# A change to a kernel

A Trainium2 kernel in Tile. Each change is traced through the code before it is run; then its result is given, and at the end why.

## The inputs

From the reference program:

~~~python
kernel_name = 'mk_conv_attn_hybrid_d2_conv_nchw256_68f6f3'
~~~

The reference program's inputs, by name, type and shape:

~~~text
x: float32 [2, 256, 64, 64]
L0_conv_W_in: float32 [256, 512]
L0_conv_conv_w: float32 [256, 4]
L0_conv_conv_b: float32 [256]
L0_conv_W_x: float32 [256, 48]
L0_conv_W_dt: float32 [16, 256]
L0_conv_b_dt: float32 [256]
L0_conv_A_log: float32 [256, 16]
L0_conv_D: float32 [256]
L0_conv_W_out: float32 [256, 256]
L1_attn_ln_gamma: float32 [256]
L1_attn_ln_beta: float32 [256]
L1_attn_f_in_proj_w: float32 [1024, 256]
L1_attn_f_conv_w: float32 [512, 1, 4]
L1_attn_f_conv_b: float32 [512]
L1_attn_f_x_proj_w: float32 [48, 512]
L1_attn_f_dt_proj_w: float32 [512, 16]
L1_attn_f_dt_proj_b: float32 [512]
L1_attn_f_A_log: float32 [512, 16]
L1_attn_f_D: float32 [512]
L1_attn_f_out_proj_w: float32 [256, 512]
L1_attn_b_in_proj_w: float32 [1024, 256]
L1_attn_b_conv_w: float32 [512, 1, 4]
L1_attn_b_conv_b: float32 [512]
L1_attn_b_x_proj_w: float32 [48, 512]
L1_attn_b_dt_proj_w: float32 [512, 16]
L1_attn_b_dt_proj_b: float32 [512]
L1_attn_b_A_log: float32 [512, 16]
L1_attn_b_D: float32 [512]
L1_attn_b_out_proj_w: float32 [256, 512]
L1_ffn_Wr: float32 [256, 8]
L1_ffn_br: float32 [8]
L1_ffn_W1: float32 [8, 256, 256]
L1_ffn_b1: float32 [8, 256]
L1_ffn_g1: float32 [8, 256]
L1_ffn_be1: float32 [8, 256]
L1_ffn_m1: float32 [8, 256]
L1_ffn_v1: float32 [8, 256]
L1_ffn_W2: float32 [8, 256, 256]
L1_ffn_b2: float32 [8, 256]
L1_ffn_g2: float32 [8, 256]
L1_ffn_be2: float32 [8, 256]
L1_ffn_m2: float32 [8, 256]
L1_ffn_v2: float32 [8, 256]
L1_ffn_Wo: float32 [8, 256, 256]
L1_ffn_bo: float32 [8, 256]
~~~

## The kernel

This version passes the check below. Parts that the changes do not touch are left out, as marked.

~~~python
from contextlib import ExitStack
import concourse.bass as bass
import concourse.tile as tile
from concourse import mybir
from concourse.masks import make_identity
from concourse._compat import with_exitstack
F32 = mybir.dt.float32
AF = mybir.ActivationFunctionType
ALU = mybir.AluOpType
AX = mybir.AxisListType
P = 128
NB, C, L = 2, 256, 4096
KC = C // P
T = 512
# ... lines 15 to 40 stand in the diff
    mean_w = const.tile([P, P], F32, name="mean_w")
    nc.vector.memset(mean_w, 1.0 / C)
    one_col = const.tile([P, 1], F32, name="one_col")
    nc.vector.memset(one_col, 1.0)
    eps5 = const.tile([P, 1], F32, name="eps5")
# ... lines 46 to 54 stand in the diff
    def centred(pool, psp, x, tag):
        n = x.shape[2]
        ps = psp.tile([P, T], F32, tag="ps", name=f"mean_{tag}")
        for k in range(KC):
            nc.tensor.matmul(ps[:, :n], mean_w, x[:, k, :], start=(k == 0), stop=(k == KC - 1))
        cen = pool.tile([P, KC, T], F32, tag="cen", name=f"cen_{tag}")
        nc.vector.tensor_tensor(
            cen, x, ps.rearrange("p (o t) -> p o t", o=1).to_broadcast([P, KC, T]), ALU.subtract
        )
        sq = pool.tile([P, KC, T], F32, tag="sq", name=f"sq_{tag}")
        nc.scalar.activation(sq, cen, AF.Square)
        var = psp.tile([P, T], F32, tag="ps", name=f"var_{tag}")
        for k in range(KC):
            nc.tensor.matmul(var, mean_w, sq[:, k, :], start=(k == 0), stop=(k == KC - 1))
        return cen, sq, var
    def over_channels(t):
        return t.rearrange("p (o t) -> p o t", o=1).to_broadcast([P, KC, T])
# ... lines 72 to 86 stand in the diff
        nc.vector.tensor_scalar(
            blk8, g16.rearrange("p (g o) -> p g o", o=1).to_broadcast([P, P // 8, 8]),
# ... lines 89 to 178 stand in the diff
                rhs = ck["nx"][:, k, ::-1] if job.flip else ck["nx"][:, k, :]
                nc.tensor.matmul(
                    ps, job.w["in"][:, k, m * P : (m + 1) * P], rhs,
# ... lines 182 to 340 stand in the diff
        ps_o = st.enter_context(tc.tile_pool(name="ps_o", bufs=1, space=PSUM))
        psp = st.enter_context(tc.tile_pool(name="psm", bufs=4, space=PSUM))
        wr = mw.tile([P, KC, E], F32, name="wr")
        nc.sync.dma_start(wr, a["Wr"].rearrange("(k p) e -> p k e", p=P))
        br = mw.tile([1, E], F32, name="br")
        nc.sync.dma_start(br, a["br"])
        bn = mw.tile([P, 2, 5, E, KC], F32, name="bn")
        nc.sync.dma_start(bn, a["bn"])
        bo = mw.tile([E, C], F32, name="bo")
        nc.sync.dma_start(bo, a["bo"])
        we = {}
        for e in range(E):
            for name in ("W1", "W2", "Wo"):
                we[name, e] = mw.tile([P, KC, C], F32, name=f"{name}_{e}")
                nc.sync.dma_start(we[name, e], a[name][e].rearrange("(k p) n -> p k n", p=P))
        nc.vector.tensor_scalar(wr, wr, 1.0 / NB, None, ALU.mult)
# ... lines 357 to 359 left out
        nc.vector.tensor_copy(
            sel, ident[:E, :E].rearrange("p (e o) -> p e o", o=1).to_broadcast([E, E, P])
# ... lines 362 to 365 left out
        of = mw.tile([P, 2, E, KC], F32, name="of")
        rsqrt(sc, bn[:, :, M_V], eps3)
        nc.vector.tensor_tensor(sc, sc, bn[:, :, M_G], ALU.mult)
        nc.vector.tensor_tensor(of, bn[:, :, M_B], bn[:, :, M_M], ALU.subtract)
        nc.vector.tensor_tensor(of, of, sc, ALU.mult)
        nc.vector.tensor_tensor(of, of, bn[:, :, M_BE], ALU.add)
        def tokens(i):
# ... lines 373 to 383 stand in the diff
                n = mk.tile([P, KC, T], F32, tag="n", name=f"n_{i}{b}", bufs=4)
                nc.vector.tensor_tensor(n, cen, over_channels(r), ALU.mult)
                xs.append(x)
                ns.append(n)
            return xs, ns
        def route(i, ns):
            q = T // P
            ps = psp.tile([P, q, E], F32, tag="ps", name=f"lg_{i}")
            for t in range(q):
                nc.tensor.matmul(ps[:, t, :], ones_row, br, start=True, stop=False)
                for b in range(NB):
                    for k in range(KC):
                        nc.tensor.matmul(
                            ps[:, t, :], ns[b][:, k, t * P : (t + 1) * P], wr[:, k, :],
                            start=False, stop=(b == NB - 1 and k == KC - 1),
                        )
            mx = mk.tile([P, q], F32, tag="mx", name=f"mx_{i}")
            nc.vector.tensor_reduce(mx, ps, AX.X, ALU.max)
            w = mk.tile([P, q, E], F32, tag="w", name=f"w_{i}")
            wide = [P, q, E]
            nc.vector.tensor_tensor(
                w, ps, mx.rearrange("p (q o) -> p q o", o=1).to_broadcast(wide), ALU.subtract
            )
            nc.scalar.activation(w, w, AF.Exp)
            sm = mk.tile([P, q], F32, tag="sm", name=f"sm_{i}")
            nc.vector.tensor_reduce(sm, w, AX.X, ALU.add)
            nc.vector.reciprocal(sm, sm)
            nc.vector.tensor_tensor(
                w, w, sm.rearrange("p (q o) -> p q o", o=1).to_broadcast(wide), ALU.mult
            )
            pt = psp.tile([P, T], F32, tag="ps", name=f"wt_{i}")
            for t in range(q):
                nc.tensor.transpose(pt[:E, t * P : (t + 1) * P], w[:, t, :], ident)
# ... lines 417 to 419 left out
        def layer(x, w, l, e, tag):
            h = mk.tile([P, KC, T], F32, tag=f"h{l}", name=f"h{l}_{tag}")
            for m in range(KC):
                ps = psp.tile([P, T], F32, tag="ps", name=f"hp{l}_{tag}_{m}")
# ... lines 424 to 428 left out
                nc.scalar.activation(
                    h[:, m, :], ps, AF.Relu,
                    bias=of[:, l, e, m : m + 1], scale=sc[:, l, e, m : m + 1],
                )
            return h
        def prepare(i):
            xs, ns = tokens(i)
            return xs, ns, route(i, ns)
        ready = prepare(0)
        for i in range(NCH):
            xs, ns, wt = ready
# ... lines 440 to 445 left out
            for e in range(E):
                wps = psp.tile([P, T], F32, tag="ps", name=f"wb_{i}_{e}")
                nc.tensor.matmul(wps, sel[:, e, :], wt, start=True, stop=True)
                wb = mk.tile([P, T], F32, tag="wb", name=f"wbs_{i}_{e}")
                nc.vector.tensor_copy(wb, wps)
                h1 = [layer(ns[b], we["W1", e], 0, e, f"{i}_{e}_{b}") for b in range(NB)]
                h2 = [layer(h1[b], we["W2", e], 1, e, f"{i}_{e}_{b}") for b in range(NB)]
                for b in range(NB):
                    nc.vector.tensor_tensor(h2[b], h2[b], over_channels(wb), ALU.mult)
# ... lines 455 to 460 left out
                if e == E // 2 and i + 1 < NCH:
                    ready = prepare(i + 1)
            for b in range(NB):
                o = mk.tile([P, KC, T], F32, tag="o", name=f"o_{i}{b}")
                nc.vector.tensor_tensor(o, y[:, b], xs[b], ALU.add)
# ... lines 466 to 468 left out
def kernel(**inputs):
    import numpy as np
    import concourse.bacc as bacc
    from concourse.bass_utils import run_bass_kernel_spmd
    g = {k: np.asarray(v) for k, v in inputs.items()}
    def parts(v):
        v = v.reshape(-1, P, *v.shape[1:])
        return np.ascontiguousarray(np.swapaxes(v, 0, 1))
# ... lines 477 to 492 stand in the diff
        [parts(g["L1_attn_ln_gamma"]), parts(g["L1_attn_ln_beta"])], axis=1
    )
    ffn = {k[7:]: v for k, v in g.items() if k.startswith("L1_ffn_")}
    for k in ("Wr", "W1", "W2", "Wo", "bo"):
        arrays[k] = ffn[k]
    arrays["br"] = ffn["br"].reshape(1, E)
    bn = np.stack([np.stack([ffn[f"{n}{l}"] for n in ("b", "g", "be", "m", "v")]) for l in (1, 2)])
    arrays["bn"] = bn.reshape(2, 5, E, KC, P).transpose(4, 0, 1, 2, 3)
    arrays = {f"in_{k}": np.ascontiguousarray(v) for k, v in arrays.items()}
    nc = bacc.Bacc("TRN2", target_bir_lowering=False, num_devices=1)
    aps = {
        k[3:]: nc.dram_tensor(k, v.shape, mybir.dt.from_np(v.dtype), kind="ExternalInput").ap()
        for k, v in arrays.items()
    }
    out = nc.dram_tensor("out_0", (NB, C, L), F32, kind="ExternalOutput").ap()
    with tile.TileContext(nc) as tc:
        hybrid_kernel(tc, aps, out)
    r = run_bass_kernel_spmd(nc, [arrays], core_ids=[0])
    return r.results[0]["out_0"].reshape(g["x"].shape)
~~~

## The check

Each version is built for the chip and then run in the instruction-level simulator with its race detector on. The run must end, and the outputs must be finite and agree with the reference within bounds. A version can fail by a data race, a semaphore race, a deadlock, NaN or inf, wrong values, a read of memory that it has not written, or a refusal by the build. The simulator fills memory that was never written with NaN and refuses most reads of bytes that still belong to an earlier tile. Tile gives a tile its slot at its first write; tiles of one tag take their slots in the order in which the code first writes them, while other ready work may be reordered; a deadlock over slots is found when the kernel is built.

## Change 1, to the kernel above

~~~diff
--- before.py
+++ after.py
@@ -15,26 +15,37 @@
 NCH = L // T
 NS = 16
 DTR = 16
-XW = DTR + 2 * NS
+QN = NS // 2
 E = 8
 V_CW, V_CB, V_DB, V_D, V_A = 0, 4, 5, 6, 7
 NV = V_A + NS
 M_B, M_G, M_BE, M_M, M_V = range(5)
 class Scan:
-    def __init__(self, params, din, batch, layer, flip):
+    def __init__(self, params, w, din, batch, layer, flip):
         self.params, self.din, self.nj = params, din, din // P
         self.batch, self.layer, self.flip = batch, layer, flip
-        self.w = {}
+        self.w = w
     def cols(self, c):
         c = NCH - 1 - c if self.flip else c
         return slice(c * T, (c + 1) * T)
+class Slots:
+    def __init__(self):
+        self.at = {}
+    def put(self, slot, queue, fn):
+        self.at.setdefault((slot, queue), []).append(fn)
+    def run(self, slot, queue):
+        for fn in self.at.pop((slot, queue), []):
+            fn()
+    def drain(self, upto):
+        for slot in range(upto):
+            for queue in ("sp", "pe", "act", "dve", "pool"):
+                self.run(slot, queue)
 @with_exitstack
 def hybrid_kernel(ctx: ExitStack, tc: tile.TileContext, a: dict, out: bass.AP):
     nc = tc.nc
     PSUM = bass.MemoryType.PSUM
     DRAM = bass.MemoryType.DRAM
     const = ctx.enter_context(tc.tile_pool(name="const", bufs=1))
-    resid = ctx.enter_context(tc.tile_pool(name="resid", bufs=1))
     drp = ctx.enter_context(tc.tile_pool(name="drp", bufs=1, space=DRAM))
     ident = const.tile([P, P], F32, name="ident")
     make_identity(nc, ident)
@@ -46,9 +57,8 @@
     nc.vector.memset(eps5, 1e-5)
     eps10 = const.tile([P, 1], F32, name="eps10")
     nc.vector.memset(eps10, 1e-10)
-    xres = resid.tile([P, KC, L], F32, name="xres")
-    t_dram = drp.tile([P, KC, L], F32, name="t_dram")
-    n2_dram = drp.tile([P, NCH, KC, T], F32, name="n2_dram")
+    t_dram = [drp.tile([P, KC, L], F32, name=f"t_dram{b}") for b in range(NB)]
+    n2_dram = [drp.tile([P, NCH, KC, T], F32, name=f"n2_dram{b}") for b in range(NB)]
     def rsqrt(dst, src, eps, scale=1.0):
         nc.scalar.activation(dst, src, AF.Ln, bias=eps, scale=scale)
         nc.scalar.activation(dst, dst, AF.Exp, scale=-0.5)
@@ -72,15 +82,18 @@
     with ExitStack() as st:
         wp = st.enter_context(tc.tile_pool(name="wp", bufs=1))
         wk = st.enter_context(tc.tile_pool(name="wk", bufs=1))
-        wk2 = st.enter_context(tc.tile_pool(name="wk2", bufs=2))
-        lnp = st.enter_context(tc.tile_pool(name="lnp", bufs=1))
-        bcp = st.enter_context(tc.tile_pool(name="bcp", bufs=3))
+        bcp = st.enter_context(tc.tile_pool(name="bcp", bufs=4))
         bcd = st.enter_context(tc.tile_pool(name="bcd", bufs=2, space=DRAM))
-        hp = st.enter_context(tc.tile_pool(name="hp", bufs=3))
+        bqp = st.enter_context(tc.tile_pool(name="bqp", bufs=6))
         ps_y = st.enter_context(tc.tile_pool(name="ps_y", bufs=1, space=PSUM))
-        psp = st.enter_context(tc.tile_pool(name="psp", bufs=4, space=PSUM))
+        ps_d = st.enter_context(tc.tile_pool(name="ps_d", bufs=2, space=PSUM))
+        psp = st.enter_context(tc.tile_pool(name="psp", bufs=2, space=PSUM))
         lngb = const.tile([P, 2, KC], F32, name="lngb")
         nc.sync.dma_start(lngb, a["ln_gb"])
+        one_row = const.tile([P, 1], F32, name="one_row")
+        nc.sync.dma_start(one_row, a["one_row"])
+        half = const.tile([P, P], F32, name="half")
+        nc.vector.tensor_scalar(half, ident, 0.5, None, ALU.mult)
         blk8 = const.tile([P, P // 8, 8], F32, name="blk8")
         g16 = const.tile([P, P // 8], F32, name="g16")
         nc.vector.tensor_reduce(g16, ident.rearrange("p (g k) -> p g k", k=8), AX.X, ALU.add)
@@ -89,90 +102,141 @@
             1.0 / 8, None, ALU.mult,
         )
         blk8 = blk8.rearrange("p g k -> p (g k)")
-        def load_weights(job, tag):
+        def load_weights(job, tag, sl):
             nj, w = job.nj, job.w
-            w["in"] = wp.tile([P, KC, 2 * job.din], F32, tag="w_in", name=f"w_in_{tag}")
-            nc.sync.dma_start(w["in"], job.params["W_in"].rearrange("(k p) n -> p k n", p=P))
-            vec = wp.tile([P, nj, NV], F32, tag="vec", name=f"vec_{tag}", bufs=2)
-            nc.sync.dma_start(vec, job.params["vec"])
-            w["x"] = wp.tile([P, nj, XW], F32, tag="w_x", name=f"w_x_{tag}")
-            nc.sync.dma_start(w["x"], job.params["W_x"].rearrange("(j p) n -> p j n", p=P))
-            w["dt"] = wp.tile([DTR, job.din], F32, tag="w_dt", name=f"w_dt_{tag}")
-            nc.sync.dma_start(w["dt"], job.params["W_dt"])
-            w["out"] = wp.tile([P, nj, C], F32, tag="w_out", name=f"w_out_{tag}", bufs=2)
-            nc.sync.dma_start(w["out"], job.params["W_out"].rearrange("(j p) n -> p j n", p=P))
-            w["conv"] = wp.tile([P, nj, 4, P], F32, tag="w_conv", name=f"w_conv_{tag}")
-            w["d"] = wp.tile([P, nj, P], F32, tag="w_d", name=f"w_d_{tag}", bufs=2)
+            def load():
+                vec = wp.tile([P, nj, NV], F32, tag="vec", name=f"vec_{tag}", bufs=2)
+                nc.sync.dma_start(vec, job.params["vec"])
+                w["vec"] = vec
+                w["in"] = wp.tile([P, KC, 2 * job.din], F32, tag="w_in", name=f"w_in_{tag}")
+                nc.sync.dma_start(w["in"], job.params["W_in"].rearrange("(k p) n -> p k n", p=P))
+                w["x"] = wp.tile([P, nj, P], F32, tag="w_x", name=f"w_x_{tag}")
+                nc.sync.dma_start(w["x"], job.params["W_x"].rearrange("(j p) n -> p j n", p=P))
+                w["dt"] = wp.tile([P, job.din], F32, tag="w_dt", name=f"w_dt_{tag}")
+                nc.sync.dma_start(w["dt"], job.params["W_dt"])
+                w["out"] = wp.tile([P, nj, C], F32, tag="w_out", name=f"w_out_{tag}", bufs=2)
+                nc.sync.dma_start(
+                    w["out"], job.params["W_out"].rearrange("(j p) n -> p j n", p=P)
+                )
+            def small():
+                w["cb"] = wp.tile([P, nj], F32, tag="w_cb", name=f"w_cb_{tag}", bufs=2)
+                nc.scalar.mul(w["cb"], w["vec"][:, :, V_CB], 0.5)
+                w["a"] = wp.tile([P, nj, NS], F32, tag="w_a", name=f"w_a_{tag}", bufs=2)
+                nc.scalar.activation(w["a"], w["vec"][:, :, V_A:], AF.Exp)
+                nc.scalar.mul(w["a"], w["a"], -1.0)
+                w["conv"] = wp.tile([P, nj, 4, P], F32, tag="w_conv", name=f"w_conv_{tag}")
+                w["d"] = wp.tile([P, nj, P], F32, tag="w_d", name=f"w_d_{tag}", bufs=2)
+            def diagonals(j):
+                for k in range(4):
+                    nc.scalar.mul(w["conv"][:, j, k, :], half, w["vec"][:, j, V_CW + k : V_CW + k + 1])
+                nc.scalar.mul(w["d"][:, j, :], ident, w["vec"][:, j, V_D : V_D + 1])
+            sl.put(0, "sp", load)
+            sl.put(1, "act", small)
             for j in range(nj):
-                for k in range(4):
-                    nc.gpsimd.tensor_scalar(
-                        w["conv"][:, j, k, :], ident,
-                        vec[:, j, V_CW + k : V_CW + k + 1], 0.5, ALU.mult, ALU.mult,
-                    )
-                nc.gpsimd.tensor_scalar(
-                    w["d"][:, j, :], ident, vec[:, j, V_D : V_D + 1], 1.0, ALU.mult, ALU.mult
-                )
-            w["cb"] = wp.tile([P, nj], F32, tag="w_cb", name=f"w_cb_{tag}", bufs=2)
-            nc.vector.tensor_scalar(w["cb"], vec[:, :, V_CB], 0.5, None, ALU.mult)
-            w["a"] = wp.tile([P, nj, NS], F32, tag="w_a", name=f"w_a_{tag}", bufs=2)
-            nc.scalar.activation(w["a"], vec[:, :, V_A:], AF.Exp)
-            nc.vector.tensor_scalar(w["a"], w["a"], -1.0, None, ALU.mult)
-            w["vec"] = vec
-            job.h = wp.tile([P, NS, nj], F32, tag="h_state", name=f"h_state_{tag}", bufs=2)
-            job.xs = wk.tile([P, nj, T + 3], F32, tag="xs", name=f"xs_{tag}")
+                sl.put(1 + j, "act", lambda j=j: diagonals(j))
+        def start_job(job, tag):
+            job.h = wp.tile([P, NS, job.nj], F32, tag="h_state", name=f"h_state_{tag}", bufs=2)
+            job.xs = wk.tile([P, job.nj, T + 3], F32, tag="xs", name=f"xs_{tag}")
             nc.vector.memset(job.xs[:, :, 0:3], 0.0)
-        def group_norm(job, tag):
-            src = a["x"][job.batch].rearrange("(k p) l -> p k l", p=P)
-            st6 = lnp.tile([P, KC, NCH, nc.vector.BN_STATS_DIM], F32, tag="st6", name=f"st6_{tag}")
-            for c in range(NCH):
-                s = slice(c * T, (c + 1) * T)
-                nc.sync.dma_start(xres[:, :, s], src[:, :, s])
-                for k in range(KC):
-                    nc.vector.bn_stats(st6[:, k, c, :], xres[:, k, s])
-            mv = lnp.tile([P, KC, 2], F32, tag="mv", name=f"mv_{tag}")
+        def stats_of(b):
+            st6 = wp.tile([P, KC, NCH, nc.vector.BN_STATS_DIM], F32, tag="st6", name=f"st6_{b}")
+            return st6
+        def group_norm(st6, jobs_of, tag):
+            mv = wk.tile([P, KC, 2], F32, tag="mv", name=f"mv_{tag}")
             for k in range(KC):
                 nc.vector.bn_aggr(mv[:, k, :], st6[:, k, :, :].rearrange("p c s -> p (c s)"))
             mean, var = mv[:, :, 0], mv[:, :, 1]
             ps = psp.tile([P, T], F32, tag="ps", name=f"gm_{tag}")
             nc.tensor.matmul(ps[:, :KC], blk8, mean, start=True, stop=True)
-            dm = lnp.tile([P, KC], F32, tag="dm", name=f"dm_{tag}")
+            dm = wk.tile([P, KC], F32, tag="dm", name=f"dm_{tag}")
             nc.vector.tensor_tensor(dm, mean, ps[:, :KC], ALU.subtract)
             nc.vector.tensor_tensor(dm, dm, dm, ALU.mult)
             nc.vector.tensor_tensor(dm, dm, var, ALU.add)
             ps2 = psp.tile([P, T], F32, tag="ps", name=f"gv_{tag}")
             nc.tensor.matmul(ps2[:, :KC], blk8, dm, start=True, stop=True)
-            job.gs = wp.tile([P, KC], F32, tag="gn_s", name=f"gn_s_{tag}")
-            rsqrt(job.gs, ps2[:, :KC], eps5)
-            job.gb = wp.tile([P, KC], F32, tag="gn_b", name=f"gn_b_{tag}")
-            nc.vector.scalar_tensor_tensor(job.gb, ps[:, :KC], -1.0, job.gs, ALU.mult, ALU.mult)
-        def normed(job, c, tag):
+            gs = wp.tile([P, KC], F32, tag="gn_s", name=f"gn_s_{tag}", bufs=2)
+            rsqrt(gs, ps2[:, :KC], eps5)
+            gb = wp.tile([P, KC], F32, tag="gn_b", name=f"gn_b_{tag}", bufs=2)
+            nc.vector.scalar_tensor_tensor(gb, ps[:, :KC], -1.0, gs, ALU.mult, ALU.mult)
+            jobs_of.gs, jobs_of.gb = gs, gb
+        l0 = dict(W_in=a["l0_W_in"], W_x=a["l0_W_x"], W_dt=a["l0_W_dt"], W_out=a["l0_W_out"], vec=a["l0_vec"])
+        lf, lb = (
+            {k: a[f"{d}_{k}"] for k in ("W_in", "W_x", "W_dt", "W_out", "vec")} for d in "fb"
+        )
+        kinds = [(l0, {}, 256, 0, False), (lf, {}, 512, 1, False), (lb, {}, 512, 1, True)]
+        jobs = [Scan(p, w, d, b, layer, flip) for p, w, d, layer, flip in kinds for b in range(NB)]
+        steps = [(job, c) for job in jobs for c in range(NCH)]
+        cks = [{} for _ in steps]
+        tags = [f"{n}_{c}" for n in range(len(jobs)) for c in range(NCH)]
+        def norm(i, s0, sl):
+            (job, c), ck, tag = steps[i], cks[i], tags[i]
             s = job.cols(c)
-            nx = wk2.tile([P, KC, T], F32, tag="nx", name=f"nx_{tag}", bufs=3)
+            b = job.batch
+            def alloc():
+                ck["nx"] = wk.tile([P, KC, T], F32, tag="nx", name=f"nx_{tag}", bufs=2)
+            if job.flip:
+                def load():
+                    alloc()
+                    nc.sync.dma_start(ck["nx"], n2_dram[b][:, NCH - 1 - c, :, :])
+                sl.put(s0, "sp", load)
+                return
+            def load_x():
+                alloc()
+                ck["x"] = wk.tile([P, KC, T], F32, tag="x", name=f"x_{tag}")
+                src = t_dram[b] if job.layer else a["x"][b].rearrange("(k p) l -> p k l", p=P)
+                nc.sync.dma_start(ck["x"], src[:, :, s])
+            sl.put(max(s0 - 4, 0), "sp", load_x)
             if job.layer == 0:
+                def scale():
+                    for k in range(KC):
+                        nc.scalar.activation(
+                            ck["nx"][:, k, :], ck["x"][:, k, :], AF.Identity,
+                            bias=job.gb[:, k : k + 1], scale=job.gs[:, k : k + 1],
+                        )
+                sl.put(s0, "act", scale)
+                return
+            def mean():
+                ck["ps"] = psp.tile([P, T], F32, tag="ps", name=f"mean_{tag}")
                 for k in range(KC):
-                    nc.vector.tensor_scalar(
-                        nx[:, k, :], xres[:, k, s],
-                        job.gs[:, k : k + 1], job.gb[:, k : k + 1], ALU.mult, ALU.add,
-                    )
-            elif job.flip:
-                nc.sync.dma_start(nx, n2_dram[:, NCH - 1 - c, :, :])
-            else:
-                x = xres[:, :, s]
-                cen, n1, var = centred(lnp, psp, x, tag)
-                r1 = lnp.tile([P, T], F32, tag="r1", name=f"r1_{tag}")
-                rsqrt(r1, var, eps5)
-                r2 = lnp.tile([P, T], F32, tag="r2", name=f"r2_{tag}")
-                rsqrt(r2, var, eps10, scale=1.0 + 1e-5)
-                nc.vector.tensor_tensor(n1, cen, over_channels(r1), ALU.mult)
-                nc.gpsimd.tensor_tensor(x, x, n1, ALU.add)
-                nc.vector.tensor_tensor(cen, cen, over_channels(r2), ALU.mult)
+                    nc.tensor.matmul(
+                        ck["ps"], mean_w, ck["x"][:, k, :], start=(k == 0), stop=(k == KC - 1)
+                    )
+            def centre():
+                ck["cen"] = wk.tile([P, KC, T], F32, tag="cen", name=f"cen_{tag}")
+                nc.vector.tensor_tensor(ck["cen"], ck["x"], over_channels(ck["ps"]), ALU.subtract)
+            def square():
+                ck["n1"] = wk.tile([P, KC, T], F32, tag="n1", name=f"n1_{tag}")
+                nc.scalar.activation(ck["n1"], ck["cen"], AF.Square)
+            def variance():
+                ck["var"] = psp.tile([P, T], F32, tag="ps", name=f"var_{tag}")
+                for k in range(KC):
+                    nc.tensor.matmul(
+                        ck["var"], mean_w, ck["n1"][:, k, :], start=(k == 0), stop=(k == KC - 1)
+                    )
+            def roots():
+                ck["r1"] = psp.tile([P, T], F32, tag="ps", name=f"r1_{tag}")
+                rsqrt(ck["r1"], ck["var"], eps5)
+                rsqrt(ck["var"], ck["var"], eps10, scale=1.0 + 1e-5)
+            def divide():
+                nc.vector.tensor_tensor(ck["n1"], ck["cen"], over_channels(ck["r1"]), ALU.mult)
+                nc.vector.tensor_tensor(ck["cen"], ck["cen"], over_channels(ck["var"]), ALU.mult)
+            def add():
+                nc.gpsimd.tensor_tensor(ck["x"], ck["x"], ck["n1"], ALU.add)
+            def affine():
                 for k in range(KC):
                     nc.scalar.activation(
-                        nx[:, k, :], cen[:, k, :], AF.Identity,
+                        ck["nx"][:, k, :], ck["cen"][:, k, :], AF.Identity,
                         bias=lngb[:, 1, k : k + 1], scale=lngb[:, 0, k : k + 1],
                     )
-                nc.sync.dma_start(n2_dram[:, c, :, :], nx)
-            return nx
+            def store():
+                nc.sync.dma_start(n2_dram[b][:, c, :, :], ck["nx"])
+                nc.sync.dma_start(t_dram[b][:, :, s], ck["x"])
+            for d, queue, fn in (
+                (0, "pe", mean), (1, "dve", centre), (1, "act", square), (2, "pe", variance),
+                (3, "act", roots), (4, "dve", divide), (4, "pool", add), (5, "act", affine),
+                (6, "sp", store),
+            ):
+                sl.put(s0 + d, queue, fn)
         def in_proj(job, ck, m, name):
             ps = psp.tile([P, T], F32, tag="ps", name=name)
             for k in range(KC):
@@ -182,159 +246,351 @@
                     start=(k == 0), stop=(k == KC - 1),
                 )
             return ps
-        def gate(job, ck, tag):
-            ck["sz"] = wk.tile([P, job.nj, T], F32, tag="sz", name=f"sz_{tag}")
-            for j in range(job.nj):
-                ps = in_proj(job, ck, job.nj + j, f"z_{tag}_{j}")
-                th = wk2.tile([P, T], F32, tag="th", name=f"thz_{tag}_{j}")
-                nc.scalar.activation(th, ps, AF.Tanh, scale=0.5)
-                nc.vector.scalar_tensor_tensor(
-                    ck["sz"][:, j, :], th, 1.0, ps, ALU.add, ALU.mult
+        def pair_tile(ck, key, j, tag, bufs):
+            if j % 2 == 0:
+                ck[key, j // 2] = wk.tile([P, 2, T], F32, tag=key, name=f"{key}_{tag}_{j}", bufs=bufs)
+            return ck[key, j // 2][:, j % 2, :]
+        def prepare(i, s0, sl, rate=1):
+            (job, c), ck, tag = steps[i], cks[i], tags[i]
+            nj, w = job.nj, job.w
+            def xs(j):
+                ps = {}
+                def pe():
+                    ps[0] = in_proj(job, ck, j, f"xs_{tag}_{j}")
+                def act():
+                    if j == 0 and c:
+                        nc.scalar.copy(job.xs[:, :, 0:3], job.xs[:, :, T : T + 3])
+                    nc.scalar.copy(job.xs[:, j, 3:], ps[0])
+                return pe, act, None
+            def conv(j):
+                v = {}
+                def pe():
+                    v["ps"] = psp.tile([P, T], F32, tag="ps", name=f"conv_{tag}_{j}")
+                    for k in range(4):
+                        nc.tensor.matmul(
+                            v["ps"], w["conv"][:, j, k, :], job.xs[:, j, k : k + T],
+                            start=(k == 0), stop=(k == 3),
+                        )
+                def act():
+                    if j == 0:
+                        nc.scalar.preload_act_table_set("exp_and_others")
+                    v["th"] = wk.tile([P, T], F32, tag="th", name=f"thx_{tag}_{j}", bufs=3)
+                    nc.scalar.activation(v["th"], v["ps"], AF.Tanh, bias=w["cb"][:, j : j + 1])
+                    nc.scalar.activation(v["th"], v["th"], AF.Identity, bias=one_col)
+                def dve():
+                    xc = pair_tile(ck, "xc", j, tag, 3)
+                    nc.vector.scalar_tensor_tensor(
+                        xc, v["ps"], w["cb"][:, j : j + 1], v["th"], ALU.add, ALU.mult
+                    )
+                return pe, act, dve
+            def x_proj():
+                v = {}
+                def pe():
+                    v["ps"] = psp.tile([P, T], F32, tag="ps", name=f"dbc_{tag}")
+                    for j in range(nj):
+                        nc.tensor.matmul(
+                            v["ps"], w["x"][:, j, :], ck["xc", j // 2][:, j % 2, :],
+                            start=(j == 0), stop=(j == nj - 1),
+                        )
+                def act():
+                    ck["dbc"] = wk.tile([P, T], F32, tag="dbc", name=f"dbc_{tag}")
+                    nc.scalar.activation(ck["dbc"], v["ps"], AF.Identity, bias=one_row)
+                    ck["bc"] = bcd.tile([2, NS, T], F32, tag="bc", name=f"bcd_{tag}")
+                    nc.sync.dma_start(
+                        ck["bc"].rearrange("h s t -> (h s) t"), ck["dbc"][DTR + 1 : DTR + 1 + 2 * NS, :]
+                    )
+                return pe, act, None
+            def softplus(j):
+                v = {}
+                def pe():
+                    v["ps"] = psp.tile([P, T], F32, tag="ps", name=f"dt_{tag}_{j}")
+                    nc.tensor.matmul(
+                        v["ps"], w["dt"][:, j * P : (j + 1) * P], ck["dbc"], start=True, stop=True
+                    )
+                def act():
+                    if j == 0:
+                        nc.scalar.preload_act_table_set("natural_log_exp_and_others")
+                    v["th"] = wk.tile([P, T], F32, tag="th", name=f"sp_{tag}_{j}", bufs=3)
+                    nc.scalar.activation(v["th"], v["ps"], AF.Abs)
+                    nc.scalar.activation(v["th"], v["th"], AF.Exp, scale=-1.0)
+                    nc.scalar.activation(v["th"], v["th"], AF.Ln, bias=one_col)
+                def dve():
+                    dt = pair_tile(ck, "dt", j, tag, 3)
+                    nc.vector.scalar_tensor_tensor(dt, v["ps"], 0.0, v["th"], ALU.max, ALU.add)
+                    if j % 2:
+                        ck["dt_done", j // 2] = True
+                return pe, act, dve
+            def gate(j):
+                v = {}
+                def pe():
+                    v["ps"] = in_proj(job, ck, nj + j, f"z_{tag}_{j}")
+                def act():
+                    if j == 0:
+                        nc.scalar.preload_act_table_set("exp_and_others")
+                    v["th"] = wk.tile([P, T], F32, tag="th", name=f"thz_{tag}_{j}", bufs=3)
+                    nc.scalar.activation(v["th"], v["ps"], AF.Tanh, scale=0.5)
+                def dve():
+                    sz = pair_tile(ck, "sz", j, tag, 4)
+                    nc.vector.scalar_tensor_tensor(sz, v["th"], 1.0, v["ps"], ALU.add, ALU.mult)
+                return pe, act, dve
+            def put(s, fns):
+                for d, queue, fn in zip(range(3), ("pe", "act", "dve"), fns):
+                    if fn is not None:
+                        sl.put(s + d, queue, fn)
+            if c == 0:
+                if "in" not in w:
+                    load_weights(job, tag, sl)
+                    s0 = max(s0, 4)
+                sl.put(s0, "act", lambda: start_job(job, tag))
+            if nj == 2 or rate == 2:
+                order = [f(j) for f in (xs, conv) for j in range(nj)]
+            else:
+                order = [xs(0), xs(1), conv(0), xs(2), conv(1), xs(3), conv(2), conv(3)]
+            for n, fns in enumerate(order):
+                put(s0 + n // rate, fns)
+            s0 += len(order) // rate
+            put(s0 + 2, x_proj())
+            s0 += 4
+            for j in range(nj):
+                put(s0 + j // rate, softplus(j))
+            s0 += nj // rate
+            if i + 1 < len(steps):
+                norm(i + 1, s0, sl)
+                s0 += 5 if steps[i + 1][0].layer and not steps[i + 1][0].flip else 1
+            for j in range(nj):
+                put(s0 + j, gate(j))
+            return s0 + nj + 2
+        quads = [
+            (i, jp, n) for i, (job, _) in enumerate(steps) for jp in range(job.nj // 2) for n in range(QN)
+        ]
+        nq = len(quads)
+        bq, bt, ct, da, y = {}, {}, {}, {}, {}
+        loads, wanted = [], []
+        def load_bc(g, h, store):
+            i, _, n = quads[g]
+            t = bcp.tile([P, 2, T], F32, tag=f"bc{h}", name=f"bc{h}_{g}")
+            nc.sync.dma_start(t, cks[i]["bc"][h, 2 * n : 2 * n + 2, :].partition_broadcast(P))
+            store[g] = t
+        def want(h, *gs):
+            loads.extend((h, g) for g in gs if g < nq)
+        def flush():
+            while loads and "bc" in cks[quads[loads[0][1]][0]]:
+                h, g = loads.pop(0)
+                load_bc(g, h, ct if h else bt)
+        def want_b(*gs):
+            wanted.extend(g for g in gs if g < nq)
+            while wanted and wanted[0] in bt and ("dt_done", quads[wanted[0]][1]) in cks[quads[wanted[0]][0]]:
+                emit_b(wanted.pop(0))
+        def emit_b(g):
+            i, jp, n = quads[g]
+            ck = cks[i]
+            if n == 0:
+                ck["xdt", jp] = wk.tile([P, 2, T], F32, tag="xdt", name=f"xdt_{g}", bufs=2)
+                nc.gpsimd.tensor_tensor(ck["xdt", jp], ck["dt", jp], ck["xc", jp], ALU.mult)
+            bq[g] = bqp.tile([P, 2, 2, T], F32, tag="bq", name=f"bq_{g}")
+            nc.gpsimd.tensor_tensor(
+                bq[g],
+                ck["xdt", jp].rearrange("p (o j) t -> p o j t", o=1).to_broadcast([P, 2, 2, T]),
+                bt.pop(g).rearrange("p s (o t) -> p s o t", o=1).to_broadcast([P, 2, 2, T]),
+                ALU.mult,
+            )
+        def emit_decay(g, s):
+            if g >= nq or ("dt_done", quads[g][1]) not in cks[quads[g][0]]:
+                return
+            i, jp, n = quads[g]
+            da[g, s] = ps_d.tile([P, 2, T], F32, tag="da", name=f"da_{g}_{s}")
+            for j in range(2):
+                nc.scalar.activation(
+                    da[g, s][:, j, :], cks[i]["dt", jp][:, j, :], AF.Exp,
+                    scale=steps[i][0].w["a"][:, 2 * jp + j, 2 * n + s : 2 * n + s + 1],
                 )
-                yield
-        def proj(job, c, ck, tag):
-            nj, w = job.nj, job.w
-            if c == 0:
-                load_weights(job, tag)
-                if job.layer == 0:
-                    group_norm(job, tag)
-                yield
-            w = job.w
-            ck["nx"] = normed(job, c, tag)
-            yield
-            if c:
-                nc.gpsimd.tensor_copy(job.xs[:, :, 0:3], job.xs[:, :, T : T + 3])
-            for j in range(nj):
-                ps = in_proj(job, ck, j, f"xs_{tag}_{j}")
-                nc.scalar.copy(job.xs[:, j, 3:], ps)
-                yield
-            ck["xc"] = wk.tile([P, nj, T], F32, tag="xc", name=f"xc_{tag}")
-            xc = ck["xc"]
-            for j in range(nj):
-                ps = psp.tile([P, T], F32, tag="ps", name=f"conv_{tag}_{j}")
-                for k in range(4):
+        def emit_scan(g, s):
+            i, jp, n = quads[g]
+            job, c = steps[i]
+            d = da[g, s]
+            for j in range(2):
+                b = bq[g][:, s, j, :]
+                nc.vector.tensor_tensor_scan(
+                    d[:, j, :] if n % 2 else b, d[:, j, :], b,
+                    job.h[:, 2 * n + s, 2 * jp + j : 2 * jp + j + 1] if c else 0.0,
+                    ALU.mult, ALU.add,
+                )
+        def emit_times_c(g, s):
+            i, jp, n = quads[g]
+            job, _ = steps[i]
+            d = da.pop((g, s))
+            nc.vector.tensor_tensor(
+                bq[g][:, s, :, :], d, ct[g][:, s : s + 1, :].to_broadcast([P, 2, T]), ALU.mult
+            )
+            nc.vector.tensor_copy(job.h[:, 2 * n + s, 2 * jp : 2 * jp + 2], d[:, :, T - 1])
+        def emit_carry(g):
+            i, jp, n = quads[g]
+            job, _ = steps[i]
+            nc.scalar.copy(
+                job.h[:, 2 * n : 2 * n + 2, 2 * jp : 2 * jp + 2], bq[g][:, :, :, T - 1]
+            )
+        def emit_times_c_quad(g):
+            nc.gpsimd.tensor_tensor(
+                bq[g], bq[g],
+                ct[g].rearrange("p s (o t) -> p s o t", o=1).to_broadcast([P, 2, 2, T]), ALU.mult,
+            )
+        def emit_sum(g, ss):
+            i, jp, n = quads[g]
+            for s in ss:
+                for j in range(2):
                     nc.tensor.matmul(
-                        ps, w["conv"][:, j, k, :], job.xs[:, j, k : k + T],
-                        start=(k == 0), stop=(k == 3),
-                    )
-                th = wk2.tile([P, T], F32, tag="th", name=f"thx_{tag}_{j}")
-                nc.scalar.activation(th, ps, AF.Tanh, bias=w["cb"][:, j : j + 1])
-                nc.scalar.activation(xc[:, j, :], ps, AF.Identity, bias=w["cb"][:, j : j + 1])
-                nc.vector.scalar_tensor_tensor(
-                    xc[:, j, :], th, 1.0, xc[:, j, :], ALU.add, ALU.mult
+                        y[i, jp][:, j, :], ident, bq[g][:, s, j, :], start=False,
+                        stop=(n == QN - 2 and s == 1),
+                    )
+        def emit_skip(i, jp):
+            job, _ = steps[i]
+            y[i, jp] = ps_y.tile([P, 2, T], F32, tag="y", name=f"y_{i}_{jp}")
+            for j in range(2):
+                nc.tensor.matmul(
+                    y[i, jp][:, j, :], job.w["d"][:, 2 * jp + j, :], cks[i]["xc", jp][:, j, :],
+                    start=True, stop=False,
                 )
-                yield
-            ps = psp.tile([P, T], F32, tag="ps", name=f"dbc_{tag}")
-            for j in range(nj):
-                nc.tensor.matmul(
-                    ps[:XW, :], w["x"][:, j, :], xc[:, j, :], start=(j == 0), stop=(j == nj - 1)
-                )
-            dbc = wk2.tile([XW, T], F32, tag="dbc", name=f"dbcs_{tag}")
-            nc.scalar.copy(dbc, ps[:XW, :])
-            ck["bc"] = bcd.tile([2, NS, T], F32, tag="bc", name=f"bc_{tag}")
-            nc.sync.dma_start(ck["bc"].rearrange("h s t -> (h s) t"), dbc[DTR:, :])
-            yield
-            ck["dt"] = wk2.tile([P, nj, T], F32, tag="dt", name=f"dt_{tag}")
-            ck["xdt"] = wk2.tile([P, nj, T], F32, tag="xdt", name=f"xdt_{tag}")
-            for j in range(nj):
-                ps = psp.tile([P, T], F32, tag="ps", name=f"dt_{tag}_{j}")
-                nc.tensor.matmul(
-                    ps, w["dt"][:, j * P : (j + 1) * P], dbc[:DTR, :], start=True, stop=True
-                )
-                ex = wk2.tile([P, T], F32, tag="th", name=f"ex_{tag}_{j}")
-                db = w["vec"][:, j, V_DB : V_DB + 1]
-                nc.vector.tensor_scalar(ex, ps, db, 40.0, ALU.add, ALU.min)
-                nc.scalar.activation(ex, ex, AF.Exp)
-                nc.scalar.activation(ex, ex, AF.Ln, bias=one_col)
-                nc.vector.scalar_tensor_tensor(ck["dt"][:, j, :], ps, db, ex, ALU.add, ALU.max)
-                nc.gpsimd.tensor_tensor(
-                    ck["xdt"][:, j, :], ck["dt"][:, j, :], xc[:, j, :], ALU.mult
-                )
-                yield
-        def state(job, c, s, ck, tag):
-            nj = job.nj
-            bc = bcp.tile([P, 2, T], F32, tag="bc", name=f"bc_{tag}_{s}")
-            nc.sync.dma_start(bc, ck["bc"][:, s, :].partition_broadcast(P))
-            da = wk2.tile([P, nj, T], F32, tag="da", name=f"da_{tag}_{s}")
-            h = hp.tile([P, nj, T], F32, tag="h", name=f"h_{tag}_{s}")
-            for j in range(nj):
-                nc.scalar.activation(
-                    da[:, j, :], ck["dt"][:, j, :], AF.Exp, scale=job.w["a"][:, j, s : s + 1]
-                )
-            nc.gpsimd.tensor_tensor(h, ck["xdt"], bc[:, 0:1, :].to_broadcast([P, nj, T]), ALU.mult)
-            for j in range(nj):
-                nc.vector.tensor_tensor_scan(
-                    h[:, j, :], da[:, j, :], h[:, j, :],
-                    job.h[:, s, j : j + 1] if c else 0.0, ALU.mult, ALU.add,
-                )
-            nc.vector.tensor_copy(job.h[:, s, :], h[:, :, T - 1])
-            return h, bc
-        def sum_states(job, s, ck, h, bc):
-            nj = job.nj
-            eng = nc.gpsimd if s % 4 == 3 else nc.vector
-            eng.tensor_tensor(h, h, bc[:, 1:2, :].to_broadcast([P, nj, T]), ALU.mult)
-            for j in range(nj):
-                nc.tensor.matmul(ck["y"][:, j, :], ident, h[:, j, :], start=False, stop=(s == NS - 1))
-        def start_sum(job, ck, tag):
-            ck["y"] = ps_y.tile([P, job.nj, T], F32, tag="y", name=f"y_{tag}")
-            for j in range(job.nj):
-                nc.tensor.matmul(
-                    ck["y"][:, j, :], job.w["d"][:, j, :], ck["xc"][:, j, :], start=True, stop=False
-                )
-        def finish(job, c, ck, tag):
-            sz, nj = ck["sz"], job.nj
-            nc.vector.scalar_tensor_tensor(sz, ck["y"], 0.5, sz, ALU.mult, ALU.mult)
-            s = job.cols(c)
+        def emit_gate(i, jp):
+            sz = cks[i]["sz", jp]
+            nc.vector.scalar_tensor_tensor(sz, y.pop((i, jp)), 0.5, sz, ALU.mult, ALU.mult)
+        def finish(i, s0, sl):
+            (job, c), ck, tag = steps[i], cks[i], tags[i]
+            s, b = job.cols(c), job.batch
+            v = {}
+            def load():
+                v["x"] = wk.tile([P, KC, T], F32, tag="xr", name=f"xr_{tag}")
+                src = t_dram[b] if job.layer else a["x"][b].rearrange("(k p) l -> p k l", p=P)
+                nc.sync.dma_start(v["x"], src[:, :, s])
+            def project(m):
+                v[m] = psp.tile([P, T], F32, tag="ps", name=f"o_{tag}_{m}")
+                for j in range(job.nj):
+                    nc.tensor.matmul(
+                        v[m], job.w["out"][:, j, m * P : (m + 1) * P], ck["sz", j // 2][:, j % 2, :],
+                        start=(j == 0), stop=(j == job.nj - 1),
+                    )
+            def add(m):
+                x = v["x"][:, m, :]
+                x = x[:, ::-1] if job.flip else x
+                nc.vector.tensor_tensor(x, v[m], x, ALU.add)
+            sl.put(max(s0 - 3, 0), "sp", load)
             for m in range(KC):
-                ps = psp.tile([P, T], F32, tag="ps", name=f"o_{tag}_{m}")
-                for j in range(nj):
-                    nc.tensor.matmul(
-                        ps, job.w["out"][:, j, m * P : (m + 1) * P], sz[:, j, :],
-                        start=(j == 0), stop=(j == nj - 1),
-                    )
-                x = xres[:, m, s]
-                x = x[:, ::-1] if job.flip else x
-                nc.vector.tensor_tensor(x, ps, x, ALU.add)
-            if job.flip and job.batch < NB - 1:
-                nc.sync.dma_start(t_dram[:, :, s], xres[:, :, s])
-        l0 = dict(W_in=a["l0_W_in"], W_x=a["l0_W_x"], W_dt=a["l0_W_dt"], W_out=a["l0_W_out"], vec=a["l0_vec"])
-        lf, lb = (
-            {k: a[f"{d}_{k}"] for k in ("W_in", "W_x", "W_dt", "W_out", "vec")} for d in "fb"
-        )
-        for b in range(NB):
-            jobs = [Scan(l0, 256, b, 0, False), Scan(lf, 512, b, 1, False), Scan(lb, 512, b, 1, True)]
-            steps = [(n, job, c) for n, job in enumerate(jobs) for c in range(NCH)]
-            cks = [{} for _ in steps]
-            tags = [f"{b}{n}{c}" for n, _, c in steps]
-            for _ in proj(steps[0][1], 0, cks[0], tags[0]):
-                pass
-            last = None
-            done = None
-            for i, (n, job, c) in enumerate(steps):
-                ck, tag = cks[i], tags[i]
-                def ahead():
-                    yield from gate(job, ck, tag)
-                    if i + 1 < len(steps):
-                        yield from proj(steps[i + 1][1], steps[i + 1][2], cks[i + 1], tags[i + 1])
-                work = ahead()
-                for s in range(NS):
-                    h, bc = state(job, c, s, ck, tag)
-                    if s == 1:
-                        if done is not None:
-                            finish(*done)
-                            done = None
-                        start_sum(job, ck, tag)
-                    if last is not None:
-                        sum_states(*last)
-                    last = (job, s, ck, h, bc)
-                    if s >= 1:
-                        for _ in range(2):
-                            next(work, None)
-                for _ in work:
-                    pass
-                done = (job, c, ck, tag)
-            sum_states(*last)
-            finish(*done)
+                sl.put(s0 + m, "pe", lambda m=m: project(m))
+                sl.put(s0 + m + 2, "dve", lambda m=m: add(m))
+            sl.put(s0 + KC + 2, "sp", lambda: nc.sync.dma_start(t_dram[b][:, :, s], v["x"]))
+        st6 = stats_of(0)
+        for q in range(4):
+            t = bqp.tile([P, KC, 2, T], F32, tag="bq", name=f"gx_{q}")
+            nc.sync.dma_start(
+                t, a["x"][0].rearrange("(k p) (q l) -> p q k l", p=P, q=4)[:, q].rearrange("p k (h t) -> p k h t", h=2)
+            )
+            for k in range(KC):
+                for h in range(2):
+                    nc.vector.bn_stats(st6[:, k, 2 * q + h, :], t[:, k, h, :])
+        group_norm(st6, jobs[0], "0")
+        sl = Slots()
+        norm(0, 4, sl)
+        sl.drain(20)
+        sl = Slots()
+        end = prepare(0, 0, sl)
+        sl.drain(end + 8)
+        want(0, 0, 1, 2)
+        want(1, 0, 1)
+        want(0, 3, 4)
+        flush()
+        want_b(0, 1, 2)
+        emit_decay(0, 0)
+        last = None
+        st6 = None
+        for i, (job, c) in enumerate(steps):
+            sl = Slots()
+            np_ = job.nj // 2
+            wide = job.nj == 4
+            if i:
+                finish(i - 1, 3 if wide else 5, sl)
+            if i + 1 < len(steps):
+                prepare(i + 1, 5 if wide else 0, sl, 1 if wide or steps[i + 1][0].nj == 2 else 2)
+            if i < 4:
+                def chunk_stats(k, c=c):
+                    v = {}
+                    def load():
+                        v["x"] = wk.tile([P, KC, T], F32, tag="cen", name=f"xst_{c}_{k}")
+                        nc.sync.dma_start(
+                            v["x"],
+                            a["x"][1].rearrange("(k p) l -> p k l", p=P)[:, :, (2 * c + k) * T : (2 * c + k + 1) * T],
+                        )
+                    def stat():
+                        for kk in range(KC):
+                            nc.vector.bn_stats(st6[:, kk, 2 * c + k, :], v["x"][:, kk, :])
+                    return load, stat
+                if i == 0:
+                    st6 = stats_of(1)
+                for k in range(2):
+                    load, stat = chunk_stats(k)
+                    sl.put(4 + 6 * k, "sp", load)
+                    sl.put(7 + 6 * k, "dve", stat)
+            if i == 5:
+                sl.put(10, "dve", lambda: group_norm(st6, jobs[1], "1"))
+            g0 = quads.index((i, 0, 0))
+            for q in range(np_ * QN):
+                g = g0 + q
+                _, jp, n = quads[g]
+                for s in range(2):
+                    slot = 2 * q + s
+                    first = slot % (2 * QN)
+                    sl.run(slot, "sp")
+                    flush()
+                    if first == 2 and last is not None:
+                        emit_gate(*last)
+                        last = None
+                    sl.run(slot, "dve")
+                    if first == 3:
+                        emit_skip(i, jp)
+                    sl.run(slot, "pe")
+                    if s == 0:
+                        if n % 2 == 0:
+                            if g >= 1:
+                                emit_sum(g - 1, (1,))
+                            if g >= 2:
+                                emit_sum(g - 2, (0, 1))
+                                bq.pop(g - 2)
+                                bq.pop(g - 1)
+                                ct.pop(g - 2)
+                                ct.pop(g - 1)
+                    elif n % 2:
+                        emit_sum(g, (0,))
+                    if first == 0 and g:
+                        pi, pjp, _ = quads[g - 1]
+                        last = (pi, pjp)
+                    if s == 0 and n % 2:
+                        emit_carry(g - 1)
+                    if s == 0:
+                        emit_decay(g, 1)
+                    else:
+                        emit_decay(g + 1, 0)
+                    sl.run(slot, "act")
+                    if s == 0 and n % 2:
+                        emit_times_c_quad(g - 1)
+                        want_b(g + 2, g + 3)
+                        want(1, g + 1, g + 2)
+                        want(0, g + 4, g + 5)
+                        flush()
+                    sl.run(slot, "pool")
+                    emit_scan(g, s)
+                    if n % 2:
+                        emit_times_c(g, s)
+            if sl.at:
+                sl.drain(64)
+                flush()
+                want_b()
+                emit_decay(g + 1, 0)
+        g = nq - 1
+        emit_sum(g, (1,))
+        emit_sum(g - 1, (0, 1))
+        i = len(steps) - 1
+        emit_gate(i, steps[i][0].nj // 2 - 1)
+        sl = Slots()
+        finish(i, 0, sl)
+        sl.drain(10)
     with ExitStack() as st:
         mw = st.enter_context(tc.tile_pool(name="mw", bufs=1))
         mk = st.enter_context(tc.tile_pool(name="mk", bufs=2))
@@ -373,11 +629,8 @@
             s = slice(i * T, (i + 1) * T)
             xs, ns = [], []
             for b in range(NB):
-                if b < NB - 1:
-                    x = mk.tile([P, KC, T], F32, tag="x", name=f"x_{i}")
-                    nc.sync.dma_start(x, t_dram[:, :, s])
-                else:
-                    x = xres[:, :, s]
+                x = mk.tile([P, KC, T], F32, tag="x", name=f"x_{i}{b}", bufs=4)
+                nc.sync.dma_start(x, t_dram[b][:, :, s])
                 cen, _, var = centred(mk, psp, x, f"m{i}{b}")
                 r = mk.tile([P, T], F32, tag="r", name=f"r_{i}{b}")
                 rsqrt(r, var, eps5)
@@ -477,16 +730,30 @@
     def vec(conv_w, conv_b, dt_b, D, A_log):
         cols = [conv_w.reshape(-1, 4), conv_b[:, None], dt_b[:, None], D[:, None], A_log]
         return parts(np.concatenate(cols, axis=1))
+    def x_cols(w):
+        o = np.zeros((w.shape[0], P), w.dtype)
+        o[:, :DTR] = w[:, :DTR]
+        o[:, DTR + 1 : DTR + 1 + 2 * NS] = w[:, DTR:]
+        return o
+    def dt_rows(w, b):
+        o = np.zeros((P, w.shape[1]), w.dtype)
+        o[:DTR] = w
+        o[DTR] = b
+        return o
     arrays = {"x": g["x"].reshape(NB, C, L)}
+    arrays["one_row"] = np.zeros((P, 1), np.float32)
+    arrays["one_row"][DTR] = 1.0
     l0 = {k[8:]: v for k, v in g.items() if k.startswith("L0_conv_")}
-    for k in ("W_in", "W_x", "W_dt", "W_out"):
+    for k in ("W_in", "W_out"):
         arrays[f"l0_{k}"] = l0[k]
+    arrays["l0_W_x"] = x_cols(l0["W_x"])
+    arrays["l0_W_dt"] = dt_rows(l0["W_dt"], l0["b_dt"])
     arrays["l0_vec"] = vec(l0["conv_w"], l0["conv_b"], l0["b_dt"], l0["D"], l0["A_log"])
     for d in "fb":
         l1 = {k[10:]: v for k, v in g.items() if k.startswith(f"L1_attn_{d}_")}
         arrays[f"{d}_W_in"] = l1["in_proj_w"].T
-        arrays[f"{d}_W_x"] = l1["x_proj_w"].T
-        arrays[f"{d}_W_dt"] = l1["dt_proj_w"].T
+        arrays[f"{d}_W_x"] = x_cols(l1["x_proj_w"].T)
+        arrays[f"{d}_W_dt"] = dt_rows(l1["dt_proj_w"].T, l1["dt_proj_b"])
         arrays[f"{d}_W_out"] = l1["out_proj_w"].T
         arrays[f"{d}_vec"] = vec(l1["conv_w"], l1["conv_b"], l1["dt_proj_b"], l1["D"], l1["A_log"])
     arrays["ln_gb"] = np.stack(
~~~

### Trace

1. Hunks in order.
- Constants: `XW` goes, `QN = 8` comes. `Scan` takes a shared `w`. `Slots` keeps closures per (slot, queue).
- `xres` goes. `t_dram` and `n2_dram` become one DRAM tile per batch.
- Pools: `bcp` bufs 4, `bqp` bufs 6, `ps_y` 1, `ps_d` 2, `psp` 2. New constants `one_row`, `half`.
- `load_weights`, `start_job`, `group_norm`, `norm`, `prepare` and `finish` become slot closures. States are handled as quads (step, pair, n) through `bq`, `bt`, `ct`, `da`, `y`.
- The last stage loads `x` from `t_dram[b]` with bufs 4. The host pads `W_x` to 128 columns and `W_dt` to 128 rows.

2. PSUM. `y` is [P,2,512] fp32, 2 banks. `da` is 2 banks times 2 bufs, 4 banks. `ps` is 2. The total is 8 of 8. Each matmul writes one `[:, j, :]`, so one bank.

3. SBUF in bytes.
- const: 4 × 512 plus small tiles, about 2,272.
- wp: vec 768, w_in 8192, w_x 2048, w_dt 2048, w_out 8192, w_conv 8192, w_d 4096, small ones about 1,600; 35,136.
- wk: nx 8192, x, cen, n1 and xr 16,384, xs 8,256, th 6144, xc 12,288, dbc 2048, dt 12,288, sz 16,384, xdt 8192, mv and dm 64; 90,240.
- bcp 32,768, bqp 49,152.
The sum is 209,568. The SBUF page of the Trainium skill gives about 208 KiB usable, 212,992. It fits by about 3.4 KB, and padding the roughly 15 small tiles to 128 bytes would still fit.

4. Does a closure run before the value it needs exists? In the loop the order per slot is sp, dve, pe, act, pool; in `drain` it is sp, pe, act, dve, pool. `centre` (dve) and `square` (act) both sit at s0+1, so a drained slot would run `square` first and fail on `ck["cen"]`. Which layer-1 norms reach a drain?
Step 14: `prepare(15)` from 0: order 4, x_proj 6, softplus 8 and 9, norm(16) at 10; slot 11 is in the loop.
Step 15: `prepare(16, 0, sl, 2)`, weights absent, so s0 = 4; eight items at rate 2 end at 8, x_proj at 10, softplus 12 and 13, norm(17) at 14. Slot 15 is the loop's last, so `centre` runs before `square`. Drained are variance 16, roots 17, divide and add 18 (dve before pool), affine 19, store 20. The order holds by one slot.
Wide steps: s0 = 5, norm at 21, store 27, gates 26 to 29 with dve at 31; all within 32.

5. Conv inputs. Narrow: xs0 pe 0, act 1; conv0 pe 2. Wide: conv3 pe 12, xs3 act 11. Rate 2: conv2 and conv3 pe 7, xs2 and xs3 act 6. History columns 0:3 are copied at j = 0 before any new column is written, and memset at c = 0. Each is written first.

6. Can the FIFO `loads` starve `ct`? At step 15, slot 6, `(0, g0+8)` blocks until `bc` exists, at act slot 11. `want(1, g0+6, g0+7)` queues behind it at slot 10. The flush at slot 12 clears all. First uses are at slot 14, `emit_times_c_quad(g0+6)` and `emit_times_c(g0+7)`. No missing key.
`wanted` holds g0+8 until slot 14, when softplus dve has set `dt_done`; then g0+8, 9 and 10 go out.

7. Slots of tags. At that moment live `bq` are g0+6 to g0+10, five of six. `xc` wide: the old pair 1 plus two new ones, three of three; the old pair 0 ended with the skip at slot 3. `dt`: likewise three. `sz`: four of four. `nx`: two of two.

8. Deadlock over `ps` with two bufs. At rate 2, xs2's write waits for xs0's ACT copy, emitted later; that copy needs nothing of xs2. At step 5, slot 10, `group_norm` writes `gm`, then `gv`, which needs softplus 1's slot. Its DVE read is emitted at slot 11, after `gb` in the code, but depends only on its own `th`. Ready work may be reordered, so no cycle forms. `var` and `r1` are adjacent tiles and coexist.

9. `emit_decay(g + 1, 0)` runs twice at the ends of steps 14 and 15, since `sl.at` is not empty. The first `da` has a writer and no reader, so it is released after that write; the second holds equal values. This is waste only.

10. Values. `xc = (ps+cb)*(th+1)` is the old product. Softplus is max(x,0)+ln(1+exp(-|x|)), with bias through row 16: `x_cols` leaves column 16 zero, `one_row` makes it 1, `dt_rows` puts the bias there. B rows are 17 to 32 and C rows 33 to 48, matching `DTR + 1`. Remaining `dbc` rows are finite zeros.
Carry: even n copies `bq[..., T-1]` before the Pool product overwrites it; odd n copies from `da`. Scans at c = 0 start from 0.0.
Sum: skip at first == 3 starts each bank, then `emit_sum(g,(0,))` in the same slot; `stop` falls on n = 6, s = 1, the last issued. The gate at first == 2 precedes the next skip.

11. DRAM order. norm(16) reads `t_dram[0]` chunk 0 in step 14, and finish(0) wrote it in step 1. The norm stores x+n1, and finish(16) reads that in step 17. Flip steps from 32 read `n2_dram[b]` and `t_dram[b]` written many steps earlier. These are Tile tiles, so dependencies are tracked. Batch 1 statistics fill steps 0 to 3, group_norm runs at step 5, first use is in step 6.

12. Operands. Pool touches only `bq`, `xdt`, `bt`, `ct`, `x`, `n1`, all SBUF. VectorE operations take one PSUM tensor at most: `da` with `bq` or `ct`, `r1` with `cen`, `y` with `sz`. PSUM writes are fp32. In the last stage four `x` slots cover two chunks of two batches. The Trainium skill does not say how `preload_act_table_set` behaves; its page on ScalarE says a compiler pass places a load before activations that need one.

13. Weighing: no fault was found. The riskiest new access is `square` reading `ck["cen"]` near the drain at step 15, closed by the rate-2 arithmetic, which leaves it at slot 15 inside the loop. The remaining risk is the preload call and the tight SBUF. The forecast is a pass.

Verdict before the run: it passes the check (chance of passing: 77 in 100).

### Result

The version passed the check. It also gave the right result on a Trainium2 chip.

## Why change 1 passed

A near version read memory that it had not written, or went out of bounds:

~~~text
RuntimeError: Attempt to read data for sbuf tensor xs_2_0_4522 (id: 664) accessed memory that's potentially conflicting with
  - xs_1_0_2229 (line 139, id: 340)
~~~

From that version to this one:

~~~diff
--- before.py
+++ after.py
@@ -343,6 +343,6 @@
                     s0 = max(s0, 4)
                 sl.put(s0, "act", lambda: start_job(job, tag))
-            if nj == 2:
-                order = [xs(0), xs(1), conv(0), conv(1)]
+            if nj == 2 or rate == 2:
+                order = [f(j) for f in (xs, conv) for j in range(nj)]
             else:
                 order = [xs(0), xs(1), conv(0), xs(2), conv(1), xs(3), conv(2), conv(3)]
~~~

The easiest place to break is step 15, the only call with `nj == 4` and rate 2. It prepares step 16, chunk 0 of job 2, with `s0 = 4`. In the loop, slot work runs "pe" before "act", so `conv(j)` must stand at least two slots after `xs(j)`: the copy into `job.xs[:, j, 3:]` is one slot after the projection. The line `order = [f(j) for f in (xs, conv) for j in range(nj)]` gives that: xs0 and xs1 project at 4 and copy at 5, conv0 and conv1 read at 6; xs2 and xs3 copy at 6, conv2 and conv3 read at 7.

The near version used the interleaved order at rate 2. There conv0 stands at 5, ahead of xs0's copy in that slot, and conv3 stands at 7, ahead of xs3's copy. The `start_job` memset had filled only columns 0:3, so past those columns its rows `j` = 0 and 1 still held the previous tile of tag `xs`, which had `nj == 2`. The message names exactly that pair, `xs_2_0_4522` and `xs_1_0_2229`; that conv0's matmul was the reader is likely, since the message names no instruction. The deciding rule is the simulator's refusal of bytes still owned by an earlier tile, together with the slot order in the code.

The trace in hindsight. Step 5 decided it: "Rate 2: conv2 and conv3 pe 7, xs2 and xs3 act 6" recounts correctly, and conv0 at 6 after the copy at 5 fits as well. Step 13 put the main risk elsewhere, in `square` near the drain; that place holds too, but the near run broke at the convolution.

Step 12 is false in "Pool touches only `bq`, `xdt`, `bt`, `ct`, `x`, `n1`": `emit_b` also reads `ck["dt", jp]` and `ck["xc", jp]`. Both come from `wk`, in SBUF.

The passing build settles the doubts about space in step 3, slot deadlock in step 8 and the doubled decay in step 9, where the release of the unread `da` was assumed. It also settles that `preload_act_table_set` is accepted.

To carry over. When staged work is packed at two items per slot, recompute for each item the slot and the in-slot queue order of the producer's write and the consumer's read, because an order safe at rate 1 can put the read first at rate 2.
